# Rescheduling the tile pipeline: PROJ and V0 of the next tile moved ahead, the top MLP moved to the work banks, pool rows reordered

A Trainium2 kernel in raw Bass, reviewed for correctness before it was run.

## The reference

~~~python
import numpy as np
import jax
import jax.numpy as jnp
def _softmax(x, axis=-1):
    return jax.nn.softmax(x, axis=axis)
def _gelu(x):
    return jax.nn.gelu(x, approximate=True)
def _silu(x):
    return jax.nn.silu(x)
def _sigmoid(x):
    return jax.nn.sigmoid(x)
def _layernorm(x, axis=-1, eps=1e-05):
    m = jnp.mean(x, axis=axis, keepdims=True)
    v = jnp.var(x, axis=axis, keepdims=True)
    return (x - m) / jnp.sqrt(v + eps)
def _scatter_add(tgt, idx, src, axis=0):
    return tgt.at[idx].add(src)
def _segment_sum(src, seg, n):
    return jax.ops.segment_sum(src, seg, n)
kernel_name = 'mk_dlrm_tower_d1_rec_r8_57a5f0'
def setup_inputs(seed: int=0):
    np.random.seed(seed)
    _w = jnp.asarray
    def _rec_inputs():
        import jax
        import jax.numpy as jnp
        _tk = jax.random.key(seed)
        dense_ctx = jax.random.normal(jax.random.fold_in(_tk, 190), (1024, 16), jnp.float32)
        ids = jnp.stack([jax.random.randint(jax.random.fold_in(_tk, 200 + f), (1024,), 0, v, jnp.int32) for f, v in enumerate([1250, 1250, 1250, 12500, 12500, 1000, 12500, 1250, 12500, 12500, 1250, 1250, 12500, 1250, 12500, 1250])], axis=1)
        tbl_0 = 0.05 * jax.random.normal(jax.random.fold_in(_tk, 500 + 0), (1250, 256), jnp.float32)
        tbl_1 = 0.05 * jax.random.normal(jax.random.fold_in(_tk, 500 + 1), (1250, 256), jnp.float32)
        tbl_2 = 0.05 * jax.random.normal(jax.random.fold_in(_tk, 500 + 2), (1250, 256), jnp.float32)
        tbl_3 = 0.05 * jax.random.normal(jax.random.fold_in(_tk, 500 + 3), (12500, 256), jnp.float32)
        tbl_4 = 0.05 * jax.random.normal(jax.random.fold_in(_tk, 500 + 4), (12500, 256), jnp.float32)
        tbl_5 = 0.05 * jax.random.normal(jax.random.fold_in(_tk, 500 + 5), (1000, 256), jnp.float32)
        tbl_6 = 0.05 * jax.random.normal(jax.random.fold_in(_tk, 500 + 6), (12500, 256), jnp.float32)
        tbl_7 = 0.05 * jax.random.normal(jax.random.fold_in(_tk, 500 + 7), (1250, 256), jnp.float32)
        tbl_8 = 0.05 * jax.random.normal(jax.random.fold_in(_tk, 500 + 8), (12500, 256), jnp.float32)
        tbl_9 = 0.05 * jax.random.normal(jax.random.fold_in(_tk, 500 + 9), (12500, 256), jnp.float32)
        tbl_10 = 0.05 * jax.random.normal(jax.random.fold_in(_tk, 500 + 10), (1250, 256), jnp.float32)
        tbl_11 = 0.05 * jax.random.normal(jax.random.fold_in(_tk, 500 + 11), (1250, 256), jnp.float32)
        tbl_12 = 0.05 * jax.random.normal(jax.random.fold_in(_tk, 500 + 12), (12500, 256), jnp.float32)
        tbl_13 = 0.05 * jax.random.normal(jax.random.fold_in(_tk, 500 + 13), (1250, 256), jnp.float32)
        tbl_14 = 0.05 * jax.random.normal(jax.random.fold_in(_tk, 500 + 14), (12500, 256), jnp.float32)
        tbl_15 = 0.05 * jax.random.normal(jax.random.fold_in(_tk, 500 + 15), (1250, 256), jnp.float32)
        _rk = jax.random.fold_in(_tk, 7)
        W_top1 = 0.125 * jax.random.normal(jax.random.fold_in(_tk, 801), (64, 512), jnp.float32)
        W_top2 = 0.0441942 * jax.random.normal(jax.random.fold_in(_tk, 802), (512, 256), jnp.float32)
        W_top3 = 0.0625 * jax.random.normal(jax.random.fold_in(_tk, 803), (256, 1), jnp.float32)
        b_top1 = jnp.zeros((512,), jnp.float32)
        b_top2 = jnp.zeros((256,), jnp.float32)
        return (dense_ctx, ids, tbl_0, tbl_1, tbl_2, tbl_3, tbl_4, tbl_5, tbl_6, tbl_7, tbl_8, tbl_9, tbl_10, tbl_11, tbl_12, tbl_13, tbl_14, tbl_15, W_top1, b_top1, W_top2, b_top2, W_top3)
    dense_ctx, ids, tbl_0, tbl_1, tbl_2, tbl_3, tbl_4, tbl_5, tbl_6, tbl_7, tbl_8, tbl_9, tbl_10, tbl_11, tbl_12, tbl_13, tbl_14, tbl_15, W_top1, b_top1, W_top2, b_top2, W_top3 = _rec_inputs()
    def _L0_rec_setup():
        import jax, jax.numpy as jnp
        import numpy as np
        B, F, E = (512, 16, 256)
        N_LAYERS = 3
        key = jax.random.key(seed)
        k1, k2, k3 = jax.random.split(key, 3)
        x = jax.random.normal(k1, (B, F, E), dtype=jnp.float32)
        Ws = jax.random.normal(k2, (N_LAYERS, F, F * F), dtype=jnp.float32) * 0.05
        bs = jax.random.normal(k3, (N_LAYERS, F), dtype=jnp.float32) * 0.05
        return {'x': x, 'Ws': Ws, 'bs': bs}
    _L0_rec_all = _L0_rec_setup()
    _L0_rec_in = {k: v for k, v in _L0_rec_all.items() if k in ('Ws', 'bs')}
    del _L0_rec_all
    return {'dense_ctx': dense_ctx, 'ids': ids, 'tbl_0': tbl_0, 'tbl_1': tbl_1, 'tbl_2': tbl_2, 'tbl_3': tbl_3, 'tbl_4': tbl_4, 'tbl_5': tbl_5, 'tbl_6': tbl_6, 'tbl_7': tbl_7, 'tbl_8': tbl_8, 'tbl_9': tbl_9, 'tbl_10': tbl_10, 'tbl_11': tbl_11, 'tbl_12': tbl_12, 'tbl_13': tbl_13, 'tbl_14': tbl_14, 'tbl_15': tbl_15, 'W_top1': W_top1, 'b_top1': b_top1, 'W_top2': W_top2, 'b_top2': b_top2, 'W_top3': W_top3, 'L0_rec_Ws': _L0_rec_in['Ws'], 'L0_rec_bs': _L0_rec_in['bs']}
def reference(dense_ctx, ids, tbl_0, tbl_1, tbl_2, tbl_3, tbl_4, tbl_5, tbl_6, tbl_7, tbl_8, tbl_9, tbl_10, tbl_11, tbl_12, tbl_13, tbl_14, tbl_15, W_top1, b_top1, W_top2, b_top2, W_top3, L0_rec_Ws, L0_rec_bs):
    import jax
    import jax.numpy as jnp
    def _L0_rec_ref(x, Ws, bs):
        import jax, jax.numpy as jnp
        import numpy as np
        B, F, E = (512, 16, 256)
        N_LAYERS = 3
        B_, F_, E_ = x.shape
        n_layers = Ws.shape[0]
        xk = x
        outs = []
        for i in range(n_layers):
            z = jnp.einsum('bfe,bge->bfge', x, xk).reshape(B_, F_ * F_, E_)
            z = jnp.swapaxes(z, 1, 2)
            z = jnp.einsum('bcl,oc->bol', z, Ws[i]) + bs[i][None, :, None]
            z = jax.nn.relu(z)
            z = jnp.sum(z, axis=-1)
            outs.append(z)
            xk = jnp.broadcast_to(z[:, :, None], (B_, F_, E_))
        return jnp.concatenate(outs, axis=1)
    e = jnp.stack([tbl_0[ids[:, 0]], tbl_1[ids[:, 1]], tbl_2[ids[:, 2]], tbl_3[ids[:, 3]], tbl_4[ids[:, 4]], tbl_5[ids[:, 5]], tbl_6[ids[:, 6]], tbl_7[ids[:, 7]], tbl_8[ids[:, 8]], tbl_9[ids[:, 9]], tbl_10[ids[:, 10]], tbl_11[ids[:, 11]], tbl_12[ids[:, 12]], tbl_13[ids[:, 13]], tbl_14[ids[:, 14]], tbl_15[ids[:, 15]]], axis=1)
    z = _L0_rec_ref(e, L0_rec_Ws, L0_rec_bs)
    z = z.reshape(z.shape[0], -1)
    h = jnp.concatenate([z, dense_ctx], axis=1)
    h = jnp.maximum(h @ W_top1 + b_top1, 0.0)
    h = jnp.maximum(h @ W_top2 + b_top2, 0.0)
    y = h @ W_top3
    return y
_drawn_inputs = setup_inputs
def setup_inputs(seed=0):
    import zlib
    import numpy as np
    out = dict(_drawn_inputs(seed))
    spreads = {'b_top1': (0.0, 2.0), 'b_top2': (0.0, 2.0)}
    factors = {'dense_ctx': 8.0}
    for name, (base, spread) in spreads.items():
        noise = np.random.default_rng([zlib.crc32(name.encode()), seed]).standard_normal(out[name].shape)
        drawn = base * np.exp(spread * noise) if base else spread * noise
        out[name] = jnp.asarray(drawn.astype(out[name].dtype))
    for name, factor in factors.items():
        out[name] = (out[name] * factor).astype(out[name].dtype)
    return out
~~~

## The kernel before

This version passed the check below.

~~~python
import concourse.bass as bass
from concourse import mybir
from contextlib import ExitStack
def dlrm_tower(nc, dense_ctx, ids, tables, W_top1, b_top1, W_top2, b_top2, W_top3, layer_W, layer_b, out):
    fp32 = mybir.dt.float32
    i32 = mybir.dt.int32
    ALU = mybir.AluOpType
    ACT = mybir.ActivationFunctionType
    AX = mybir.AxisListType
    B, F = ids.shape
    L, O, E = layer_W.shape
    T = B // 128
    H = E // 128
    HB = H * 128
    D = dense_ctx.shape[1]
    C1 = W_top1.shape[1] // 128
    C2 = W_top2.shape[1] // 128
    KIN = L * O + D
    G8 = 128 // O
    NP = F // 2
    POOL_ROWS = [(0, 1, 15), (4, 5, 11), (12, 13, 3), (13, 14, 2), (14, 15, 1)]
    VEC_FIELDS = [11, 10, 9, 8, 7, 6, 5, 3, 2, 1]
    QUAD = 4
    RING_1 = 44
    RING = 44
    vec_segments = []
    at = 0
    for f in VEC_FIELDS:
        g, left = f + 1, F - 1 - f
        while left:
            n = min(left, RING_1 - at) if at < RING_1 else left
            vec_segments.append((f, g, n, at if at < RING_1 else at - RING_1, at))
            g, left, at = g + n, left - n, at + n
    VEC_PAIRS = at
    POOL_PAIRS = sum(n for _, _, n in POOL_ROWS)
    assert VEC_PAIRS + POOL_PAIRS == F * (F - 1) // 2 and VEC_PAIRS - RING_1 == RING
    NV = len(vec_segments)
    NPOOL = len(POOL_ROWS)
    VQ, PQ = VEC_PAIRS // QUAD, POOL_PAIRS // QUAD
    V0, PROJ, V1, P0, DIAG, P1, V2, V3, V4, V5 = range(10)
    USES = 10
    SETS = {DIAG: [("d", q) for q in range(4)], V0: [("v", q) for q in range(0, 4)],
            P0: [("p", q) for q in range(0, 4)], V1: [("v", q) for q in range(4, 8)],
            P1: [("p", q) for q in range(4, PQ)], V2: [("v", q) for q in range(8, 12)],
            V3: [("v", q) for q in range(12, 16)], V4: [("v", q) for q in range(16, 20)],
            V5: [("v", q) for q in range(20, VQ)]}
    ORDER = sorted(SETS)
    NS = len(ORDER)
    RELUED = 8
    SQUARES = 2
    FPS = F // SQUARES
    OPERANDS = [5, 4, 3, 2, 1, 0]
    NOP = len(OPERANDS)
    def set_pairs(u):
        return QUAD * len(SETS[u]) // 4
    def last_segment(f_list):
        return max(i for i, s in enumerate(vec_segments) if s[0] in f_list)
    freed_after = [last_segment([f for f in VEC_FIELDS if f // 2 == n]) + 1 for n in OPERANDS]
    def segments_before_quad(q):
        need = QUAD * (q + 1)
        return min(i for i, s in enumerate(vec_segments) if s[4] + s[2] >= need) + 1
    def pool_rows_before_quad(q):
        total = 0
        for i, (_, _, n) in enumerate(POOL_ROWS):
            total += n
            if total >= QUAD * (q + 1):
                return i + 1
    def ring_guard(seg):
        _, _, n, slot, number = seg
        first_turn = number < RING_1
        readers = []
        for u, quads in SETS.items():
            for kind, q in quads:
                if kind != "v":
                    continue
                for s in range(QUAD * q, QUAD * q + QUAD):
                    turn1 = s < RING_1
                    if turn1 != first_turn and slot <= (s if turn1 else s - RING_1) < slot + n:
                        readers.append(u)
        return (1 if first_turn else 0), max(readers) if readers else None
    CH = 4
    OC = O // CH
    def count(per_tile, t, n):
        return per_tile * (t + 2) + n
    ctx = ExitStack()
    with ctx:
        def sb(name, shape, dt=fp32):
            return ctx.enter_context(nc.sbuf_tensor(name, shape, dt))
        def ps(name, shape):
            return ctx.enter_context(nc.psum_tensor(name, shape, fp32))
        def sem(name):
            return ctx.enter_context(nc.semaphore(name))
        ids_sb = sb("ids_sb", [128, 2, F], i32)
        X = [sb(f"X{p}", [128, F, E]) for p in range(2)]
        XT = [sb(f"XT{p}", [128, F, HB]) for p in range(2)]
        vec_pairs = sb("vec_pairs", [128, RING, HB])
        pool_pairs = sb("pool_pairs", [128, POOL_PAIRS, HB])
        squares = sb("squares", [128, F, HB])
        relued = sb("relued", [128, RELUED, 512])
        partial = sb("partial", [128, 4, 128])
        proj = sb("proj", [128, 4, 128])
        cross = sb("cross", [128, O, F * F])
        mlp_in = [sb(f"mlp_in{p}", [128, KIN]) for p in range(2)]
        mlp_inT = sb("mlp_inT", [KIN, 128])
        hidden1 = sb("hidden1", [128, C1, 128])
        hidden2 = sb("hidden2", [128, C2, 128])
        tick_word = sb("tick_word", [1, 1])
        y_row = sb("y_row", [1, 2, 128])
        ident = sb("ident", [128, 128])
        pick_in_32 = sb("pick_in_32", [128, 32])
        spread32 = sb("spread32", [O, 4, 32])
        layer_rows = sb("layer_rows", [L * O, E])
        bias_in = sb("bias_in", [O, 1])
        WT = sb("WT", [128, H, 64])
        bias0 = sb("bias0", [128, 2])
        bias12 = sb("bias12", [128, 2 * O])
        w1 = sb("w1", [KIN, C1, 128])
        w2 = sb("w2", [128, C1, C2 * 128])
        w3 = sb("w3", [128, C2])
        b1 = sb("b1", [128, C1])
        b2 = sb("b2", [128, C2])
        turn_bank = [ps(f"turn_bank{i}", [128, 512]) for i in range(2)]
        operand_bank = [ps(f"operand_bank{i}", [128, 512]) for i in range(2)]
        work_bank = [ps(f"work_bank{i}", [128, 512]) for i in range(2)]
        sum_bank = ps("sum_bank", [128, 512])
        proj_bank = ps("proj_bank", [128, 512])
        z0_ps = sum_bank[:, 0:O]
        mlp_inT_ps = sum_bank[0:KIN, 128:256]
        ids_in = [sem(f"ids_in{p}") for p in range(2)]
        dense_in = [sem(f"dense_in{p}") for p in range(2)]
        y_out = [sem(f"y_out{p}") for p in range(2)]
        gathered = [sem(f"gathered{f}") for f in range(F)]
        weights_in = sem("weights_in")
        mlp_weights_in = sem("mlp_weights_in")
        tick = sem("tick")
        const_pool = sem("const_pool")
        const_vec = sem("const_vec")
        setup_vec = sem("setup_vec")
        setup_pe = sem("setup_pe")
        setup_act = sem("setup_act")
        turned = sem("turned")
        xt_ready = sem("xt_ready")
        operand_ready = sem("operand_ready")
        vec_done = sem("vec_done")
        pool_done = sem("pool_done")
        squared = sem("squared")
        work_filled = sem("work_filled")
        work_drained = sem("work_drained")
        set_summed = sem("set_summed")
        sums_copied = sem("sums_copied")
        z0_ready = sem("z0_ready")
        z0_kept = sem("z0_kept")
        proj_ready = sem("proj_ready")
        crossed = sem("crossed")
        cross_summed = sem("cross_summed")
        mlp_pe = sem("mlp_pe")
        mlp_act = sem("mlp_act")
        MA = C1 + C2 + 2
        block = ctx.enter_context(nc.Block())
        def steps(step):
            step(0, 0, 0, True, True, False)
            with nc_loop[0](0, (T - 2) // 2) as i:
                step(2 * i + 1, 1, i, True, True, True)
                step(2 * i + 2, 0, i, True, True, True)
            step(T - 1, 1, (T - 2) // 2, True, False, True)
            step(T, 0, (T - 2) // 2, False, False, True)
        nc_loop = [None]
        @block.sync
        def _(sp):
            def fetch_ids(t, p, first):
                if not first:
                    sp.wait_ge(turned, NP * (t - 1))
                sp.dma_start(ids_sb[:, p, :], ids[bass.ds(t * 128, 128), :]).then_inc(ids_in[p], 16)
            def fetch_dense(t, p, first):
                if not first:
                    sp.wait_ge(mlp_pe, count(4, t - 2, 1))
                sp.dma_start(mlp_in[p][:, L * O:KIN],
                             dense_ctx[bass.ds(t * 128, 128), :]).then_inc(dense_in[p], 16)
            fetch_ids(0, 0, True)
            fetch_ids(1, 1, True)
            sp.dma_start(layer_rows[:, :], layer_W.rearrange("l o e -> (l o) e")).then_inc(weights_in, 16)
            sp.dma_start(bias12[:, :], layer_b.rearrange("l o -> (l o)")[None, O:L * O]
                         .to_broadcast([128, 2 * O])).then_inc(weights_in, 16)
            with nc.allow_non_contiguous_dma(reason="16 biases, once"):
                sp.dma_start(bias_in[:, :], layer_b[0:1, :].rearrange("l o -> o l")).then_inc(weights_in, 16)
            fetch_dense(0, 0, True)
            fetch_dense(1, 1, True)
            sp.dma_start(w1[:, :, :], W_top1.rearrange("k (c n) -> k c n", n=128)).then_inc(mlp_weights_in, 16)
            sp.dma_start(w2[:, :, :], W_top2.rearrange("(c k) n -> k c n", k=128)).then_inc(mlp_weights_in, 16)
            with nc.allow_non_contiguous_dma(reason="768 biases and 256 weights, once"):
                sp.dma_start(w3[:, :], W_top3.rearrange("(c k) o -> k (c o)", k=128)).then_inc(mlp_weights_in, 16)
                sp.dma_start(b1[:, :], b_top1.rearrange("(c k) -> k c", k=128)).then_inc(mlp_weights_in, 16)
                sp.dma_start(b2[:, :], b_top2.rearrange("(c k) -> k c", k=128)).then_inc(mlp_weights_in, 16)
            fetch_ids(2, 0, False)
            fetch_ids(3, 1, False)
            with sp.Fori(0, (T - 4) // 2) as i:
                fetch_dense(2 * i + 2, 0, False)
                fetch_ids(2 * i + 4, 0, False)
                fetch_dense(2 * i + 3, 1, False)
                fetch_ids(2 * i + 5, 1, False)
            fetch_dense(T - 2, 0, False)
            fetch_dense(T - 1, 1, False)
        @block.gpsimd
        def _(pool):
            def take_waits(n):
                if not (isinstance(n, int) and n == 0):
                    pool.wait_ge(tick, n)
                pool.tensor_tensor(tick_word[:, :], ident[0:1, 0:1], ident[0:1, 0:1], ALU.mult).then_inc(tick, 1)
            def gathers(t, p, k):
                first = isinstance(k, int) and k == 0
                pool.wait_ge(ids_in[p], 16 * (k + 1))
                if not first:
                    for f in range(F):
                        pool.wait_ge(gathered[f], 16 * t)
                    pool.wait_ge(turned, NP * (t - 1))
                    pool.wait_ge(operand_ready, NOP * (t - 2) + OPERANDS.index(F // 4) + 1)
                    take_waits(2 * (t - 2) + 1)
                elif t == 1:
                    for f in range(F):
                        pool.wait_ge(gathered[f], 16)
                for f in reversed(range(F)):
                    if f == F // 2 - 1 and not first:
                        pool.wait_ge(operand_ready, NOP * (t - 1))
                        take_waits(2 * (t - 2) + 2)
                    pool.indirect_dma_start(
                        X[p][:, f, :], None, tables[f][:, :],
                        bass.IndirectOffsetOnAxis(ap=ids_sb[:, p, f:f + 1], axis=0)).then_inc(gathered[f], 16)
            def pairs(t, p):
                at = 0
                pool.wait_ge(xt_ready, NP * (t + 1))
                if not (isinstance(t, int) and t == 0):
                    pool.wait_ge(work_filled, USES * t)
                for f, g, n in POOL_ROWS:
                    pool.tensor_tensor(pool_pairs[:, at:at + n, :],
                                       XT[p][:, f:f + 1, :].to_broadcast([128, n, HB]),
                                       XT[p][:, g:g + n, :], ALU.mult).then_inc(pool_done, 1)
                    at += n
            pool.memset(ident[:, :], 0.0).then_inc(const_pool, 1)
            gathers(0, 0, 0)
            pool.wait_ge(const_pool, 1)
            pool.affine_select(out=ident[:, :], in_=ident[:, :], compare_op=ALU.not_equal, fill=1.0,
                               base=0, pattern=[[-1, 128]], channel_multiplier=1).then_inc(const_pool, 1)
            gathers(1, 1, 0)
            pool.wait_ge(const_pool, 2)
            take_waits(0)
            pairs(0, 0)
            with pool.Fori(0, (T - 2) // 2) as i:
                gathers(2 * i + 2, 0, i + 1)
                pairs(2 * i + 1, 1)
                gathers(2 * i + 3, 1, i + 1)
                pairs(2 * i + 2, 0)
            pairs(T - 1, 1)
        @block.scalar
        def _(act):
            def turn_copy(t, p, n, first=False):
                m = NP - 1 - n
                act.wait_ge(turned, NP * t + m + 1)
                if m == 0 and not first:
                    act.wait_ge(vec_done, NV * (t - 1))
                    act.wait_ge(pool_done, NPOOL * (t - 1))
                    act.wait_ge(squared, SQUARES * (t - 1))
                    act.wait_ge(work_filled, USES * (t - 2) + PROJ + 1)
                act.activation(XT[p][:, 2 * n:2 * n + 2, :], turn_bank[m % 2][:, :], ACT.Copy).then_inc(xt_ready, 1)
            def square(t, p, i, first):
                if i == 0:
                    act.wait_ge(xt_ready, NP * (t + 1))
                    if not first:
                        act.wait_ge(work_filled, USES * (t - 1) + DIAG + 1)
                act.activation(squares[:, i * FPS:(i + 1) * FPS, :], XT[p][:, i * FPS:(i + 1) * FPS, :],
                               ACT.Square).then_inc(squared, 1)
            def relu_set(t, u, first):
                s = ORDER.index(u)
                act.wait_ge(work_filled, USES * t + u + 1)
                if s >= RELUED:
                    act.wait_ge(set_summed, NS * t + s - RELUED + 1)
                elif not first:
                    act.wait_ge(set_summed, NS * t)
                cols = 128 * set_pairs(u)
                twice = u != DIAG
                act.activation(relued[:, s % RELUED, 0:cols], work_bank[u % 2][:, 0:cols], ACT.Relu,
                               bias=bias0[:, 1:2] if twice else bias0[:, 0:1],
                               scale=2.0 if twice else 1.0).then_inc(work_drained, 1)
            def copy_sums(t):
                act.wait_ge(set_summed, NS * (t + 1))
                act.activation(partial[:, :, :], sum_bank[:, :], ACT.Copy).then_inc(sums_copied, 1)
            def copy_proj(t, first):
                act.wait_ge(work_filled, USES * t + PROJ + 1)
                if not first:
                    act.wait_ge(proj_ready, t)
                act.activation(proj[:, :, :], work_bank[PROJ % 2][:, :], ACT.Copy).then_inc(work_drained, 1)
            def sum_cross(t, p, l, c):
                act.wait_ge(crossed, count(2 * CH, t, CH * l + c + 1))
                for o in range(OC * c, OC * c + OC):
                    last = act.activation(cross[:, o, :], cross[:, o, :], ACT.Relu,
                                          bias=bias12[:, O * l + o:O * l + o + 1],
                                          accum_out=mlp_in[p][:, O * (l + 1) + o:O * (l + 1) + o + 1])
                last.then_inc(cross_summed, 1)
            def mlp(t, p, k, part):
                act.wait_ge(mlp_pe, count(4, t, part + 1))
                if part == 0:
                    act.activation(mlp_inT[:, :], mlp_inT_ps, ACT.Copy).then_inc(mlp_act, 1)
                elif part == 1:
                    for c in range(C1):
                        act.activation(hidden1[:, c, :], turn_bank[0][:, c * 128:(c + 1) * 128], ACT.Relu,
                                       bias=b1[:, c:c + 1]).then_inc(mlp_act, 1)
                elif part == 2:
                    for c in range(C2):
                        act.activation(hidden2[:, c, :], turn_bank[1][:, c * 128:(c + 1) * 128], ACT.Relu,
                                       bias=b2[:, c:c + 1]).then_inc(mlp_act, 1)
                else:
                    act.wait_ge(y_out[p], 16 * (k + 1))
                    act.activation(y_row[0:1, p, :], turn_bank[1][0:1, 256:384], ACT.Copy).then_inc(mlp_act, 1)
                    act.wait_ge(mlp_act, count(MA, t, MA))
                    act.dma_start(out[bass.ds(t * 128, 128), :].rearrange("b o -> o b"),
                                  y_row[0:1, p, :]).then_inc(y_out[p], 16)
            def step(t, p, k, front, fetch, back):
                first = isinstance(t, int) and t == 0
                q = 1 - p
                if back:
                    copy_sums(t - 1)
                if front:
                    square(t, p, 0, first)
                if back:
                    sum_cross(t - 1, q, 0, 0)
                    sum_cross(t - 1, q, 0, 1)
                if front:
                    relu_set(t, V0, first)
                if fetch:
                    turn_copy(t + 1, q, 7, first)
                if back:
                    sum_cross(t - 1, q, 0, 2)
                if fetch:
                    turn_copy(t + 1, q, 6)
                if back:
                    sum_cross(t - 1, q, 0, 3)
                if front:
                    copy_proj(t, first)
                if fetch:
                    turn_copy(t + 1, q, 5)
                    turn_copy(t + 1, q, 4)
                if front:
                    square(t, p, 1, first)
                    relu_set(t, V1, first)
                    relu_set(t, P0, first)
                    relu_set(t, DIAG, first)
                    relu_set(t, P1, first)
                    relu_set(t, V2, first)
                for c, n in enumerate((3, 2, 1, 0)):
                    if back:
                        sum_cross(t - 1, q, 1, c)
                    if fetch:
                        turn_copy(t + 1, q, n)
                if back:
                    mlp(t - 1, q, k, 0)
                    mlp(t - 1, q, k, 1)
                    mlp(t - 1, q, k, 2)
                if front:
                    relu_set(t, V3, first)
                if back:
                    mlp(t - 1, q, k, 3)
                if front:
                    relu_set(t, V4, first)
                    relu_set(t, V5, first)
            act.wait_ge(setup_pe, 1)
            act.wait_ge(const_vec, 1)
            for h in range(H):
                act.activation(WT[:, h, 0:O], work_bank[0][:, 48 * h:48 * h + O], ACT.Copy).then_inc(setup_act, 1)
                act.activation(WT[:, h, 2 * O:4 * O], work_bank[0][:, 48 * h + O:48 * h + 3 * O],
                               ACT.Copy).then_inc(setup_act, 1)
            for i in range(2):
                act.activation(bias0[:, i:i + 1], work_bank[0][:, 128:129], ACT.Copy,
                               scale=1.0 + i).then_inc(setup_act, 1)
            act.wait_ge(setup_act, 6)
            act.wait_ge(mlp_weights_in, 80)
            act.nop().then_inc(cross_summed, 2 * 2 * CH)
            act.nop().then_inc(mlp_act, 2 * MA)
            for p in range(2):
                act.nop().then_inc(y_out[p], 16)
            for n in reversed(range(NP)):
                turn_copy(0, 0, n, True)
            nc_loop[0] = act.Fori
            steps(step)
            for p in range(2):
                act.wait_ge(y_out[p], 16 * (T // 2 + 1))
        @block.tensor
        def _(pe):
            def turn(t, p, n, first=False):
                m = NP - 1 - n
                for f in (2 * n + 1, 2 * n):
                    pe.wait_ge(gathered[f], 16 * (t + 1))
                if not (first and m < 2):
                    pe.wait_ge(xt_ready, NP * t + m - 1)
                if m == 0 and not first:
                    pe.wait_ge(mlp_act, count(MA, t - 3, MA))
                for i in range(2):
                    for h in range(H):
                        last = pe.transpose(turn_bank[m % 2][:, 256 * i + 128 * h:256 * i + 128 * h + 128],
                                            X[p][:, 2 * n + i, 128 * h:128 * h + 128], ident[:, :])
                last.then_inc(turned, 1)
            def operand(t, p, m, first=False):
                n = OPERANDS[m]
                if m >= 2:
                    pe.wait_ge(vec_done, NV * t + freed_after[m - 2])
                elif not first:
                    pe.wait_ge(vec_done, NV * (t - 1) + freed_after[NOP - 2 + m])
                for f in (2 * n, 2 * n + 1):
                    pe.wait_ge(gathered[f], 16 * (t + 1))
                for i in range(2):
                    for h in range(H):
                        last = pe.transpose(
                            operand_bank[m % 2][:, 256 * i + 128 * h:256 * i + 128 * h + 128],
                            X[p][:, 2 * n + i, 128 * h:128 * h + 128], ident[:, :])
                last.then_inc(operand_ready, 1)
            def wait_work_bank(t, u, first):
                if not (first and u < 2):
                    pe.wait_ge(work_drained, USES * t + u - 1)
            def contract(t, u, first):
                wait_work_bank(t, u, first)
                for kind in ("v", "p", "d"):
                    quads = [q for k, q in SETS[u] if k == kind]
                    if quads and kind == "v":
                        pe.wait_ge(vec_done, NV * t + segments_before_quad(quads[-1]))
                    elif quads and kind == "p":
                        pe.wait_ge(pool_done, NPOOL * t + pool_rows_before_quad(quads[-1]))
                    elif quads:
                        pe.wait_ge(squared, SQUARES * (t + 1))
                for h in range(H):
                    n = set_pairs(u)
                    for j in range(4):
                        kind, q = SETS[u][n * j // QUAD]
                        slot = QUAD * q + n * j % QUAD
                        if kind == "v" and slot >= RING_1:
                            slot -= RING_1
                        src = {"v": vec_pairs, "p": pool_pairs, "d": squares}[kind]
                        last = pe.matmul(work_bank[u % 2][32 * j:32 * j + 32, 0:128 * n], WT[:, h, 0:32],
                                         src[:, slot:slot + n, 128 * h:128 * h + 128],
                                         start=(h == 0), stop=(h == H - 1))
                last.then_inc(work_filled, 1)
            def add_sets(t, uses, first):
                s = ORDER.index(uses[-1])
                pe.wait_ge(work_drained, USES * t + uses[-1] + 1)
                if uses[0] == ORDER[0] and not first:
                    pe.wait_ge(mlp_act, count(MA, t - 1, 1))
                for u in uses:
                    s = ORDER.index(u)
                    j = s % 4
                    cols = 128 * set_pairs(u)
                    pe.matmul(sum_bank[32 * j:32 * j + 32, 0:cols], pick_in_32[:, :], relued[:, s % RELUED, 0:cols],
                              start=(s < 4), stop=(s + 4 >= NS)).then_inc(set_summed, 1)
            def project(t, p, first):
                wait_work_bank(t, PROJ, first)
                pe.wait_ge(xt_ready, NP * (t + 1))
                for h in range(H):
                    for j in range(4):
                        last = pe.matmul(work_bank[PROJ % 2][32 * j:32 * j + 32, :], WT[:, h, 32:64],
                                         XT[p][:, 4 * j:4 * j + 4, 128 * h:128 * h + 128],
                                         start=(h == 0), stop=(h == H - 1))
                last.then_inc(work_filled, 1)
            def turn_proj(t):
                pe.wait_ge(work_drained, USES * t + PROJ + 1)
                pe.wait_ge(crossed, count(2 * CH, t - 1, 2 * CH))
                for i in range(4):
                    last = pe.transpose(proj_bank[:, 128 * i:128 * i + 128], proj[:, i, :], ident[:, :])
                last.then_inc(proj_ready, 1)
            def finish_z0(t):
                pe.wait_ge(sums_copied, t + 1)
                pe.wait_ge(z0_kept, count(1, t - 1, 1))
                for k in range(4):
                    last = pe.matmul(z0_ps, partial[:, k, :], pick_in_32[:, 0:O], start=(k == 0), stop=(k == 3))
                last.then_inc(z0_ready, 1)
            def mlp(t, p, k, part):
                if part == 0:
                    pe.wait_ge(cross_summed, count(2 * CH, t, 2 * CH))
                    pe.wait_ge(z0_kept, count(1, t, 1))
                    pe.wait_ge(dense_in[p], 16 * (k + 1))
                    pe.matmul(mlp_inT_ps, mlp_in[p][:, :], ident[:, :], start=True, stop=True).then_inc(mlp_pe, 1)
                elif part == 1:
                    pe.wait_ge(mlp_act, count(MA, t, 1))
                    pe.wait_ge(xt_ready, NP * T if isinstance(t, int) and t >= T - 2 else NP * (t + 3))
                    for c in range(C1):
                        last = pe.matmul(turn_bank[0][:, c * 128:(c + 1) * 128], w1[:, c, :], mlp_inT[:, :],
                                         start=True, stop=True)
                    last.then_inc(mlp_pe, 1)
                elif part == 2:
                    pe.wait_ge(mlp_act, count(MA, t, 1 + C1))
                    for m in range(C2):
                        for c in range(C1):
                            last = pe.matmul(turn_bank[1][:, m * 128:(m + 1) * 128], w2[:, c, m * 128:(m + 1) * 128],
                                             hidden1[:, c, :], start=(c == 0), stop=(c == C1 - 1))
                    last.then_inc(mlp_pe, 1)
                else:
                    pe.wait_ge(mlp_act, count(MA, t, 1 + C1 + C2))
                    for m in range(C2):
                        last = pe.matmul(turn_bank[1][0:1, 256:384], w3[:, m:m + 1], hidden2[:, m, :],
                                         start=(m == 0), stop=(m == C2 - 1))
                    last.then_inc(mlp_pe, 1)
            def step(t, p, k, front, fetch, back):
                first = isinstance(t, int) and t == 0
                q = 1 - p
                if back:
                    finish_z0(t - 1)
                if front and not first:
                    operand(t, p, 2)
                if front:
                    contract(t, V0, first)
                if front and not first:
                    operand(t, p, 3)
                if fetch:
                    turn(t + 1, q, 7)
                if front:
                    project(t, p, first)
                if fetch:
                    turn(t + 1, q, 6)
                    turn(t + 1, q, 5)
                    turn(t + 1, q, 4)
                if front:
                    contract(t, V1, first)
                    operand(t, p, 4)
                    contract(t, P0, first)
                    contract(t, DIAG, first)
                    contract(t, P1, first)
                    contract(t, V2, first)
                if fetch:
                    turn(t + 1, q, 3)
                if front:
                    operand(t, p, 5)
                    turn_proj(t)
                if fetch:
                    turn(t + 1, q, 2)
                    turn(t + 1, q, 1)
                    turn(t + 1, q, 0)
                if back:
                    mlp(t - 1, q, k, 0)
                    mlp(t - 1, q, k, 1)
                if fetch:
                    operand(t + 1, q, 0)
                if back:
                    mlp(t - 1, q, k, 2)
                if front:
                    contract(t, V3, first)
                    add_sets(t, (V0, V1, P0, DIAG), first)
                if back:
                    mlp(t - 1, q, k, 3)
                if front:
                    contract(t, V4, first)
                if fetch:
                    operand(t + 1, q, 1)
                if front:
                    contract(t, V5, first)
                    add_sets(t, (P1, V2, V3, V4), first)
                    add_sets(t, (V5,), first)
            pe.wait_ge(const_pool, 2)
            pe.wait_ge(const_vec, 1)
            pe.wait_ge(weights_in, 48)
            for h in range(H):
                pe.transpose(work_bank[0][:, 48 * h:48 * h + 48], layer_rows[:, 128 * h:128 * h + 128],
                             ident[0:L * O, 0:L * O])
            pe.matmul(work_bank[0][:, 128:129], spread32[:, :, :], bias_in[:, :], start=True,
                      stop=True).then_inc(setup_pe, 1)
            pe.nop().then_inc(mlp_pe, 2 * 4)
            pe.wait_ge(setup_act, 6)
            for n in reversed(range(NP)):
                turn(0, 0, n, True)
                if n in OPERANDS[0:4]:
                    operand(0, 0, OPERANDS.index(n), True)
            pe.wait_ge(mlp_weights_in, 80)
            nc_loop[0] = pe.Fori
            steps(step)
        @block.vector
        def _(vec):
            def segments(t, p, fields, first):
                for i, seg in enumerate(vec_segments):
                    f, g, n, slot, _ = seg
                    if f not in fields:
                        continue
                    m = OPERANDS.index(f // 2)
                    vec.wait_ge(operand_ready, NOP * t + m + 1)
                    vec.wait_ge(xt_ready, NP * t + NP - (g // 2))
                    back, use = ring_guard(seg)
                    if use is not None and not (first and back):
                        vec.wait_ge(work_filled, USES * (t - back) + use + 1)
                    col = 256 * (f % 2)
                    vec.tensor_tensor(vec_pairs[:, slot:slot + n, :],
                                      operand_bank[m % 2][:, None, col:col + HB].to_broadcast([128, n, HB]),
                                      XT[p][:, g:g + n, :], ALU.mult).then_inc(vec_done, 1)
            def keep_z0(t, p):
                vec.wait_ge(z0_ready, t + 1)
                vec.wait_ge(mlp_pe, count(4, t - 2, 1))
                vec.tensor_copy(mlp_in[p][:, 0:O], z0_ps).then_inc(z0_kept, 1)
            def cross_products(t, p, l):
                if l == 0:
                    vec.wait_ge(z0_kept, count(1, t, 1))
                    vec.wait_ge(proj_ready, t + 1)
                    vec.wait_ge(cross_summed, count(2 * CH, t - 1, 2 * CH))
                else:
                    vec.wait_ge(cross_summed, count(2 * CH, t, CH))
                z = mlp_in[p][:, None, O * l:O * l + O, None].to_broadcast([128, OC, O, F])
                P = proj_bank[:, :].rearrange("p (x l o) -> p l o x", l=2, o=O)
                for c in range(CH):
                    vec.tensor_tensor(cross[:, OC * c:OC * c + OC, :].rearrange("p o (g x) -> p o g x", x=F),
                                      z, P[:, l, OC * c:OC * c + OC, None, :].to_broadcast([128, OC, O, F]),
                                      ALU.mult).then_inc(crossed, 1)
            def step(t, p, k, front, fetch, back):
                first = isinstance(t, int) and t == 0
                if front:
                    segments(t, p, (11, 10, 9, 8), first)
                if back:
                    keep_z0(t - 1, 1 - p)
                    cross_products(t - 1, 1 - p, 0)
                if front:
                    segments(t, p, (7, 6, 5), first)
                if back:
                    cross_products(t - 1, 1 - p, 1)
                if front:
                    segments(t, p, (3, 2, 1), first)
            vec.memset(WT[:, :, :], 0.0).then_inc(setup_vec, 1)
            vec.wait_ge(const_pool, 2)
            vec.tensor_reduce(pick_in_32[:, :], ident[:, :].rearrange("p (j c) -> p c j", c=32),
                              AX.X, ALU.add).then_inc(setup_vec, 1)
            vec.tensor_copy(spread32[:, :, :], ident[0:O, None, 0:32].to_broadcast([O, 4, 32])).then_inc(setup_vec, 1)
            vec.wait_ge(setup_vec, 3)
            vec.nop().then_inc(const_vec, 1)
            vec.nop().then_inc(z0_kept, 2)
            vec.nop().then_inc(crossed, 2 * 2 * CH)
            nc_loop[0] = vec.Fori
            steps(step)
_TABLES = [f"tbl_{f}" for f in range(16)]
_INS = ["dense_ctx", "ids"] + _TABLES + ["W_top1", "b_top1", "W_top2", "b_top2", "W_top3", "L0_rec_Ws", "L0_rec_bs"]
_OUTS = [((1024, 1), "float32")]
def kernel(**inputs):
    import numpy as _np
    import concourse.bacc as _bacc
    from concourse import mybir as _mybir
    from concourse.bass_utils import run_bass_kernel_spmd as _run
    nc = _bacc.Bacc("TRN2", target_bir_lowering=False, num_devices=1)
    arrays, args = {}, {}
    for name in _INS:
        a = _np.ascontiguousarray(inputs[name])
        arrays[f"in_{name}"] = a
        args[name] = nc.dram_tensor(f"in_{name}", a.shape, _mybir.dt.from_np(a.dtype), kind="ExternalInput").ap()
    shape, dtype = _OUTS[0]
    y = nc.dram_tensor("out_y", shape, _mybir.dt.from_np(_np.dtype(dtype)), kind="ExternalOutput").ap()
    dlrm_tower(nc, args["dense_ctx"], args["ids"], [args[n] for n in _TABLES], args["W_top1"], args["b_top1"],
               args["W_top2"], args["b_top2"], args["W_top3"], args["L0_rec_Ws"], args["L0_rec_bs"], y)
    r = _run(nc, [arrays], core_ids=[0])
    return r.results[0]["out_y"]
~~~

## The change

The change removes stalls from the software pipeline. The projection, the first vector set and the first half of the squares for tile t+1 are now done at the end of step t. The z0 reduction and the layer-0 cross sums are done in their own tile's step, while the top MLP runs at the end of the following step. The MLP's PSUM outputs move from `turn_bank` to `work_bank`, in the gap between the drain of PROJ/V0 and the refill by V1/P0. The pool rows are reordered so that each can start once the transposed fields it needs have arrived.

~~~diff
--- before.py
+++ after.py
@@ -17,9 +17,9 @@
     C2 = W_top2.shape[1] // 128
     KIN = L * O + D
     G8 = 128 // O
     NP = F // 2
-    POOL_ROWS = [(0, 1, 15), (4, 5, 11), (12, 13, 3), (13, 14, 2), (14, 15, 1)]
+    POOL_ROWS = [(14, 15, 1), (13, 14, 2), (12, 13, 3), (4, 5, 11), (0, 1, 15)]
     VEC_FIELDS = [11, 10, 9, 8, 7, 6, 5, 3, 2, 1]
     QUAD = 4
     RING_1 = 44
     RING = 44
@@ -36,9 +36,9 @@
     assert VEC_PAIRS + POOL_PAIRS == F * (F - 1) // 2 and VEC_PAIRS - RING_1 == RING
     NV = len(vec_segments)
     NPOOL = len(POOL_ROWS)
     VQ, PQ = VEC_PAIRS // QUAD, POOL_PAIRS // QUAD
-    V0, PROJ, V1, P0, DIAG, P1, V2, V3, V4, V5 = range(10)
+    PROJ, V0, V1, P0, DIAG, P1, V2, V3, V4, V5 = range(10)
     USES = 10
     SETS = {DIAG: [("d", q) for q in range(4)], V0: [("v", q) for q in range(0, 4)],
             P0: [("p", q) for q in range(0, 4)], V1: [("v", q) for q in range(4, 8)],
             P1: [("p", q) for q in range(4, PQ)], V2: [("v", q) for q in range(8, 12)],
@@ -226,21 +226,21 @@
                         X[p][:, f, :], None, tables[f][:, :],
                         bass.IndirectOffsetOnAxis(ap=ids_sb[:, p, f:f + 1], axis=0)).then_inc(gathered[f], 16)
             def pairs(t, p):
                 at = 0
-                pool.wait_ge(xt_ready, NP * (t + 1))
                 if not (isinstance(t, int) and t == 0):
-                    pool.wait_ge(work_filled, USES * t)
+                    pool.wait_ge(work_filled, USES * (t - 1) + P1 + 1)
                 for f, g, n in POOL_ROWS:
+                    pool.wait_ge(xt_ready, NP * t + NP - f // 2)
                     pool.tensor_tensor(pool_pairs[:, at:at + n, :],
                                        XT[p][:, f:f + 1, :].to_broadcast([128, n, HB]),
                                        XT[p][:, g:g + n, :], ALU.mult).then_inc(pool_done, 1)
                     at += n
             pool.memset(ident[:, :], 0.0).then_inc(const_pool, 1)
-            gathers(0, 0, 0)
             pool.wait_ge(const_pool, 1)
             pool.affine_select(out=ident[:, :], in_=ident[:, :], compare_op=ALU.not_equal, fill=1.0,
                                base=0, pattern=[[-1, 128]], channel_multiplier=1).then_inc(const_pool, 1)
+            gathers(0, 0, 0)
             gathers(1, 1, 0)
             pool.wait_ge(const_pool, 2)
             take_waits(0)
             pairs(0, 0)
@@ -300,68 +300,57 @@
                 if part == 0:
                     act.activation(mlp_inT[:, :], mlp_inT_ps, ACT.Copy).then_inc(mlp_act, 1)
                 elif part == 1:
                     for c in range(C1):
-                        act.activation(hidden1[:, c, :], turn_bank[0][:, c * 128:(c + 1) * 128], ACT.Relu,
+                        act.activation(hidden1[:, c, :], work_bank[0][:, c * 128:(c + 1) * 128], ACT.Relu,
                                        bias=b1[:, c:c + 1]).then_inc(mlp_act, 1)
                 elif part == 2:
                     for c in range(C2):
-                        act.activation(hidden2[:, c, :], turn_bank[1][:, c * 128:(c + 1) * 128], ACT.Relu,
+                        act.activation(hidden2[:, c, :], work_bank[1][:, c * 128:(c + 1) * 128], ACT.Relu,
                                        bias=b2[:, c:c + 1]).then_inc(mlp_act, 1)
                 else:
                     act.wait_ge(y_out[p], 16 * (k + 1))
-                    act.activation(y_row[0:1, p, :], turn_bank[1][0:1, 256:384], ACT.Copy).then_inc(mlp_act, 1)
+                    act.activation(y_row[0:1, p, :], work_bank[1][0:1, 256:384], ACT.Copy).then_inc(mlp_act, 1)
                     act.wait_ge(mlp_act, count(MA, t, MA))
                     act.dma_start(out[bass.ds(t * 128, 128), :].rearrange("b o -> o b"),
                                   y_row[0:1, p, :]).then_inc(y_out[p], 16)
             def step(t, p, k, front, fetch, back):
                 first = isinstance(t, int) and t == 0
                 q = 1 - p
-                if back:
-                    copy_sums(t - 1)
-                if front:
-                    square(t, p, 0, first)
-                if back:
-                    sum_cross(t - 1, q, 0, 0)
-                    sum_cross(t - 1, q, 0, 1)
-                if front:
-                    relu_set(t, V0, first)
                 if fetch:
                     turn_copy(t + 1, q, 7, first)
-                if back:
-                    sum_cross(t - 1, q, 0, 2)
-                if fetch:
                     turn_copy(t + 1, q, 6)
-                if back:
-                    sum_cross(t - 1, q, 0, 3)
-                if front:
-                    copy_proj(t, first)
-                if fetch:
-                    turn_copy(t + 1, q, 5)
-                    turn_copy(t + 1, q, 4)
                 if front:
                     square(t, p, 1, first)
-                    relu_set(t, V1, first)
-                    relu_set(t, P0, first)
-                    relu_set(t, DIAG, first)
-                    relu_set(t, P1, first)
-                    relu_set(t, V2, first)
-                for c, n in enumerate((3, 2, 1, 0)):
+                    for u in (V1, P0, DIAG, P1, V2):
+                        relu_set(t, u, first)
+                for c, n in enumerate((5, 4, 3, 2)):
                     if back:
                         sum_cross(t - 1, q, 1, c)
                     if fetch:
                         turn_copy(t + 1, q, n)
-                if back:
-                    mlp(t - 1, q, k, 0)
-                    mlp(t - 1, q, k, 1)
-                    mlp(t - 1, q, k, 2)
+                if fetch:
+                    turn_copy(t + 1, q, 1)
+                    turn_copy(t + 1, q, 0)
                 if front:
                     relu_set(t, V3, first)
-                if back:
-                    mlp(t - 1, q, k, 3)
+                if fetch:
+                    square(t + 1, q, 0, False)
                 if front:
                     relu_set(t, V4, first)
                     relu_set(t, V5, first)
+                    copy_sums(t)
+                if fetch:
+                    copy_proj(t + 1, False)
+                if front:
+                    sum_cross(t, p, 0, 0)
+                if fetch:
+                    relu_set(t + 1, V0, False)
+                for part in range(4):
+                    if back:
+                        mlp(t - 1, q, k, part)
+                    if front and part < 3:
+                        sum_cross(t, p, 0, part + 1)
             act.wait_ge(setup_pe, 1)
             act.wait_ge(const_vec, 1)
             for h in range(H):
                 act.activation(WT[:, h, 0:O], work_bank[0][:, 48 * h:48 * h + O], ACT.Copy).then_inc(setup_act, 1)
@@ -370,15 +359,18 @@
             for i in range(2):
                 act.activation(bias0[:, i:i + 1], work_bank[0][:, 128:129], ACT.Copy,
                                scale=1.0 + i).then_inc(setup_act, 1)
             act.wait_ge(setup_act, 6)
-            act.wait_ge(mlp_weights_in, 80)
             act.nop().then_inc(cross_summed, 2 * 2 * CH)
             act.nop().then_inc(mlp_act, 2 * MA)
             for p in range(2):
                 act.nop().then_inc(y_out[p], 16)
             for n in reversed(range(NP)):
                 turn_copy(0, 0, n, True)
+            square(0, 0, 0, True)
+            copy_proj(0, True)
+            relu_set(0, V0, True)
+            act.wait_ge(mlp_weights_in, 80)
             nc_loop[0] = act.Fori
             steps(step)
             for p in range(2):
                 act.wait_ge(y_out[p], 16 * (T // 2 + 1))
@@ -389,10 +381,8 @@
                 for f in (2 * n + 1, 2 * n):
                     pe.wait_ge(gathered[f], 16 * (t + 1))
                 if not (first and m < 2):
                     pe.wait_ge(xt_ready, NP * t + m - 1)
-                if m == 0 and not first:
-                    pe.wait_ge(mlp_act, count(MA, t - 3, MA))
                 for i in range(2):
                     for h in range(H):
                         last = pe.transpose(turn_bank[m % 2][:, 256 * i + 128 * h:256 * i + 128 * h + 128],
                                             X[p][:, 2 * n + i, 128 * h:128 * h + 128], ident[:, :])
@@ -413,8 +403,12 @@
                 last.then_inc(operand_ready, 1)
             def wait_work_bank(t, u, first):
                 if not (first and u < 2):
                     pe.wait_ge(work_drained, USES * t + u - 1)
+                if u == V1:
+                    pe.wait_ge(mlp_act, count(MA, t - 2, 1 + C1))
+                if u == P0:
+                    pe.wait_ge(mlp_act, count(MA, t - 2, MA))
             def contract(t, u, first):
                 wait_work_bank(t, u, first)
                 for kind in ("v", "p", "d"):
                     quads = [q for k, q in SETS[u] if k == kind]
@@ -439,9 +433,9 @@
             def add_sets(t, uses, first):
                 s = ORDER.index(uses[-1])
                 pe.wait_ge(work_drained, USES * t + uses[-1] + 1)
                 if uses[0] == ORDER[0] and not first:
-                    pe.wait_ge(mlp_act, count(MA, t - 1, 1))
+                    pe.wait_ge(mlp_act, count(MA, t - 2, 1))
                 for u in uses:
                     s = ORDER.index(u)
                     j = s % 4
                     cols = 128 * set_pairs(u)
@@ -467,89 +461,95 @@
                 pe.wait_ge(z0_kept, count(1, t - 1, 1))
                 for k in range(4):
                     last = pe.matmul(z0_ps, partial[:, k, :], pick_in_32[:, 0:O], start=(k == 0), stop=(k == 3))
                 last.then_inc(z0_ready, 1)
+            def last_tile(t):
+                return isinstance(t, int) and t == T - 1
+            def near_end(t):
+                return isinstance(t, int) and t >= T - 2
             def mlp(t, p, k, part):
                 if part == 0:
                     pe.wait_ge(cross_summed, count(2 * CH, t, 2 * CH))
-                    pe.wait_ge(z0_kept, count(1, t, 1))
+                    pe.wait_ge(z0_kept, count(1, t, 1 if last_tile(t) else 2))
                     pe.wait_ge(dense_in[p], 16 * (k + 1))
                     pe.matmul(mlp_inT_ps, mlp_in[p][:, :], ident[:, :], start=True, stop=True).then_inc(mlp_pe, 1)
                 elif part == 1:
                     pe.wait_ge(mlp_act, count(MA, t, 1))
-                    pe.wait_ge(xt_ready, NP * T if isinstance(t, int) and t >= T - 2 else NP * (t + 3))
+                    pe.wait_ge(work_drained, USES * T if near_end(t) else USES * (t + 2) + PROJ + 1)
                     for c in range(C1):
-                        last = pe.matmul(turn_bank[0][:, c * 128:(c + 1) * 128], w1[:, c, :], mlp_inT[:, :],
+                        last = pe.matmul(work_bank[0][:, c * 128:(c + 1) * 128], w1[:, c, :], mlp_inT[:, :],
                                          start=True, stop=True)
                     last.then_inc(mlp_pe, 1)
                 elif part == 2:
                     pe.wait_ge(mlp_act, count(MA, t, 1 + C1))
+                    pe.wait_ge(work_drained, USES * T if near_end(t) else USES * (t + 2) + V0 + 1)
                     for m in range(C2):
                         for c in range(C1):
-                            last = pe.matmul(turn_bank[1][:, m * 128:(m + 1) * 128], w2[:, c, m * 128:(m + 1) * 128],
+                            last = pe.matmul(work_bank[1][:, m * 128:(m + 1) * 128], w2[:, c, m * 128:(m + 1) * 128],
                                              hidden1[:, c, :], start=(c == 0), stop=(c == C1 - 1))
                     last.then_inc(mlp_pe, 1)
                 else:
                     pe.wait_ge(mlp_act, count(MA, t, 1 + C1 + C2))
                     for m in range(C2):
-                        last = pe.matmul(turn_bank[1][0:1, 256:384], w3[:, m:m + 1], hidden2[:, m, :],
+                        last = pe.matmul(work_bank[1][0:1, 256:384], w3[:, m:m + 1], hidden2[:, m, :],
                                          start=(m == 0), stop=(m == C2 - 1))
                     last.then_inc(mlp_pe, 1)
             def step(t, p, k, front, fetch, back):
                 first = isinstance(t, int) and t == 0
                 q = 1 - p
-                if back:
-                    finish_z0(t - 1)
-                if front and not first:
-                    operand(t, p, 2)
-                if front:
-                    contract(t, V0, first)
-                if front and not first:
-                    operand(t, p, 3)
                 if fetch:
                     turn(t + 1, q, 7)
-                if front:
-                    project(t, p, first)
-                if fetch:
                     turn(t + 1, q, 6)
-                    turn(t + 1, q, 5)
-                    turn(t + 1, q, 4)
                 if front:
                     contract(t, V1, first)
                     operand(t, p, 4)
                     contract(t, P0, first)
+                if fetch:
+                    turn(t + 1, q, 5)
+                if front:
                     contract(t, DIAG, first)
                     contract(t, P1, first)
                     contract(t, V2, first)
                 if fetch:
+                    turn(t + 1, q, 4)
+                if front:
+                    operand(t, p, 5)
+                if fetch:
                     turn(t + 1, q, 3)
                 if front:
-                    operand(t, p, 5)
                     turn_proj(t)
                 if fetch:
                     turn(t + 1, q, 2)
                     turn(t + 1, q, 1)
                     turn(t + 1, q, 0)
-                if back:
-                    mlp(t - 1, q, k, 0)
-                    mlp(t - 1, q, k, 1)
+                if front:
+                    contract(t, V3, first)
                 if fetch:
                     operand(t + 1, q, 0)
-                if back:
-                    mlp(t - 1, q, k, 2)
-                if front:
-                    contract(t, V3, first)
+                if front:
                     add_sets(t, (V0, V1, P0, DIAG), first)
-                if back:
-                    mlp(t - 1, q, k, 3)
+                if fetch:
+                    operand(t + 1, q, 1)
                 if front:
                     contract(t, V4, first)
-                if fetch:
-                    operand(t + 1, q, 1)
-                if front:
                     contract(t, V5, first)
                     add_sets(t, (P1, V2, V3, V4), first)
                     add_sets(t, (V5,), first)
+                if fetch:
+                    operand(t + 1, q, 2)
+                if front:
+                    finish_z0(t)
+                if fetch:
+                    project(t + 1, q, False)
+                    contract(t + 1, V0, False)
+                if back:
+                    mlp(t - 1, q, k, 0)
+                if fetch:
+                    operand(t + 1, q, 3)
+                if back:
+                    mlp(t - 1, q, k, 1)
+                    mlp(t - 1, q, k, 2)
+                    mlp(t - 1, q, k, 3)
             pe.wait_ge(const_pool, 2)
             pe.wait_ge(const_vec, 1)
             pe.wait_ge(weights_in, 48)
             for h in range(H):
@@ -562,8 +562,10 @@
             for n in reversed(range(NP)):
                 turn(0, 0, n, True)
                 if n in OPERANDS[0:4]:
                     operand(0, 0, OPERANDS.index(n), True)
+            project(0, 0, True)
+            contract(0, V0, True)
             pe.wait_ge(mlp_weights_in, 80)
             nc_loop[0] = pe.Fori
             steps(step)
         @block.vector
~~~

## The check

The check is the build for the chip, then a run in the instruction-level simulator with its race detector on. The run must end, and the outputs must be finite and agree with the reference within bounds. The ways it can end:

A. it passes
B. a data race: two accesses to the same memory (SBUF, PSUM or DRAM) that nothing orders, a PSUM bank conflict among them
C. a semaphore race: a wait that different increments can meet, or an increment or clear that is not ordered with a wait and can change what the wait sees
D. deadlock or hang: instructions wait on each other for ever, whether the build finds the cycle, the simulator stops, or the run times out
E. NaN or inf turns up in an output or on the way
F. wrong values: finite, but they differ from the reference by more than the check allows
G. a read of memory that was never written or still holds another tile's data, or an access out of bounds
H. the build refuses the kernel: no space, an operand or instruction that the hardware rules do not allow, or a check of the builder such as low-precision accumulation
I. the chip stops the program with an error

## The review, before the run

Sizes: T=8, NV=11, NPOOL=5, USES=10, NS=9, MA=8. Uses are now PROJ=0, V0=1, V1=2, P0=3 up to V5=9, with even uses in `work_bank[0]` and odd ones in `work_bank[1]`.

**work_bank (most changed).** PE fills PROJ, V0 in the prologue, then V1..V5 and the next tile's PROJ, V0 in each step. ACT drains in the same order, so `USES*t+u+1` names one use on both `work_filled` and `work_drained`. The general guard `USES*t+u-1` is the previous use of the same bank.
- MLP part 1 of tile s runs in step s+1 and waits for `USES*(t+2)+PROJ+1`, so bank 0 is empty. Part 2 waits for `+V0+1`, so bank 1 is empty.
- V1 of tile s+2 waits for `count(MA, t-2, 1+C1)`, and P0 for `count(MA, t-2, MA)`. These cover hidden1 and then hidden2/y.
- For t=0 and 1 the thresholds are 5, 13 and 8, 16, all met by the initial 16.
- Tiles 6 and 7 use `USES*T`=80, the exact total. Tile 7's part 1 also follows all of tile 6's MLP through `mlp_act`≥73.

**sum_bank (least trusted).** The order is add_sets(t), copy_sums, finish_z0, keep_z0(t), mlp(t-1) part 0, its ACT copy, add_sets(t+1).
- Part 0 waits for `z0_kept` at `count(1,t,2)`, which is keep_z0 of the following tile. Tile 7 waits for 1, as no later tile exists.
- add_sets now waits for `count(MA, t-2, 1)`, which matches the MLP's new place.
- At t=1 no earlier MLP exists and the threshold 9 is already met. The z0 read of tile 0 is still ordered. VectorE waits for `z0_kept` in `cross_products`, then runs fields 7 and 6 of tile 1, and contract(1,V1) waits for 6 segments of tile 1 on `vec_done`.
- The start flags per quadrant are unchanged and every group reopens with start.

**turn_bank.** The MLP no longer uses it, so dropping the `mlp_act` wait in `turn` is sound. `NP*t+m-1` remains the guard.

**squares.** ACT's order is half 0 of t+1 in step t, then half 1 in step t+1. Half 0 waits for DIAG(t), and DIAG waits for 2(t+1).

**XT and pool_pairs.**
- The row waits `NP*t+NP-f//2` come to 1, 2, 2, 6, 8 copies. Each covers every field of its row, since copying descends.
- P0 needs 16 pairs, hence four rows (1+2+3+11=17). P1 needs all five.
- `USES*(t-1)+P1+1` follows both readers of `pool_pairs`.
- Pair order cannot change the sum, because one W serves all pairs.

**Ring.** The guards recompute with the new numbers. Field 5's second part waits for V0(t), 3 and 2 for V1, 1 for V2. First-turn segments wait for V2..V5 of t-1.

**relued, partial, proj, cross, mlp_in.**
- relu V0(t+1) waits for NS*(t+1), issued before that contract.
- copy_proj(t+1) waits for turn_proj(t).
- `partial` is protected by set_summed from after finish_z0(t-1).
- `cross_summed` stays in the order (t,0), (t,1), (t+1,0).
- keep_z0(t) waits until mlp(t-2) part 0 has read `mlp_in`.

**Deadlock.**
- ACT's sum_cross(t,0,0) waits for VectorE's step t+1, which needs operands 0 and 1 of t+1, V2..V4(t) and finish_z0(t). PE issues all of these before project(t+1) and without waiting for that ACT step.
- PE's mlp(t-1) part 0 needs keep_z0(t), which does not need operand 3, issued after it.
- contract(t,V1) needs field 6, which needs operand 2 from step t-1.
- turn 3 needs copy 5, behind sum_cross(t-1,1,0), which needs only fields 7, 6, 5.
- gathers(t+1) precede pairs(t) and of the operands need only tile t-1's. `fetch_dense` waits for an MLP two steps ahead of the gather it blocks.
- Step 7 without fetch and step 8 with back alone also close.

**Other.** Setup's reads of `work_bank[0]` finish before project(0) through `setup_act`≥6. The `mlp_weights_in` waits on ACT and PE still precede the first MLP. Shapes, SBUF size, semaphores and arithmetic are unchanged.

Chances: A 86%, B 5%, C 1%, D 4%, E 0.5%, F 2%, G 0.5%, H 1%, I 0%.

Forecast: A

## The result

The version passed the check.

## Which parts matter

Each of these was run through the same check:

- the change without its part at lines 21 to 239 (from `POOL_ROWS = [(0, 1, 15), (4, 5, 11), (12, 13, 3), (13, 14, 2), (14, 15`) of the kernel before: failed with a data race ("RaceCondition: Single-core race (core 0) / WRITE(X0) without proper synchronization with prior op WRITE(X0) that updates gathered15 to 16, but this WRITE only waited on gathered15 >= 0. Both are SDMA packets (numbered per (queue, engine) ring, over the whole run, in the order their producers registered them): prior is packets on SWDGE queue 0 (qPoolDynamic) engines 0,1,2,3,4,5,6,7,8,9,10,11,12,13,14,15 (#0 on engine 0); current is packets on SWDGE queue 0 (qPoolDynamic) engines 0,1,2,3,4,5,6,7,8,9,10,11,12,13,14,15 (#16 on engine 0): same ring (engine 0)")

## Why

The full change passed, so the orderings below held in the simulator. What each guard prevents is derived from the code unless a run is named.

**First gathers.** The only run with a part left out concerns this move. The part ends at line 239, the old `gathers(0, 0, 0)`. The new `gathers(0, 0, 0)` is inserted after the `affine_select`, below that line.

Undoing only lines 21 to 239 therefore leaves two calls. In `gathers`, `k == 0` skips the first wait block, and `elif t == 1` waits on `gathered[f]` only for tile 1. The second call for tile 0 then rewrites X0 with no wait on `gathered15`.

The message says the same: "this WRITE only waited on gathered15 >= 0". Its packet numbers #0 and #16 fit one full call of 16 gathers followed by a second. In the full version the call occurs once. It reads nothing from `ident`, so running it after the `affine_select` is harmless.

**Work banks.** PE fills and ACT drains in one order: PROJ, V0, V1 to V5. PROJ=0 and V0=1 match it, so each count names one use.
- MLP part 1 of tile s waits for `USES * (t + 2) + PROJ + 1` and part 2 for `+ V0 + 1`, so each bank is empty when the MLP enters.
- V1 of tile s+2 waits for `count(MA, t - 2, 1 + C1)`, after the hidden1 reads of bank 0. P0 waits for `count(MA, t - 2, MA)`, after the y copy out of bank 1.
- Without its `mlp_act` wait, P0's other waits would let it overwrite the y row in bank 1 before ACT copies it (not run). V1's wait repeats one that PE already made: MLP part 2 of tile s, earlier in PE's program, waits for the same count.

**Sum bank.** `add_sets(t)` now waits for `count(MA, t - 2, 1)`. In code order, PE's `add_sets` of step t stands before `mlp(t - 1, q, k, 0)` at the end of that step.

Had the old `t - 1` stayed, tile 1 would need `mlp_act` at 17. Only 16 are preset, and the 17th comes from a copy that needs that later PE matmul. PE would wait on its own later instruction: a deadlock (not run).

Part 0 of tile t-1 also waits for `z0_kept` at t+3, that is, 2 preset plus `keep_z0` of tiles 0 to t. With the old 1 it could write `mlp_inT_ps` while VectorE still reads `z0_ps` of tile t in the same bank (not run). The last tile has no successor, so `last_tile` lowers the wait to 10, which is the exact total.

The z0 read is ordered before the next tile's `add_sets` through VectorE's program. `cross_products` waits for `z0_kept`, fields 7 and 6 follow, and V1 needs 6 segments of that tile.

**Pool rows.** The waits `NP * t + NP - f // 2` give 1, 2, 2, 6 and 8 copies. Each covers all fields of its row, since the copies descend from pair 7. `USES * (t - 1) + P1 + 1` comes after both readers of `pool_pairs`.

**What is not settled.** The failing run stops at the doubled gather. It says nothing about the row order, the PROJ/V0 numbering or the new waits in `pairs`. No guard was removed alone.

## On a chip

The pass leaves open how the dense completion increments from several engines behave: the Trainium skill's "VectorE: DVE Perf Modes" warns of a trn2 deadlock under high-rate semaphore increments, and here several engines signal on completion, VectorE after every data instruction. No chip run is shown, so neither that nor the gain in speed is known.

## The review in hindsight

The forecast was right. The deciding step was counting the `work_bank` thresholds against the new use order, together with the `sum_bank` chain. That included the hard case at tile 1, where `mlp_act` is already met and the z0 read is ordered through VectorE's program and V1's wait for 6 segments. The count for the last tile was also checked.

There is one real gap. The review never mentions that `gathers(0, 0, 0)` moved below the `affine_select`, and this is the only place where a run with a part left out failed. Checking it takes one look. The call must occur once, because `k == 0` skips every wait on `gathered[f]` for tile 0, and the gathers do not touch `ident`. Leaving it out did not change the forecast.

`sum_bank` was named least trusted, and no run shown tests that choice.

## What to carry to other kernels

When a call that omits its waits on the first trip is moved, check that the old place is gone: here, the run that put the old call back beside the new one, among other lines, ended in a write-write race on X0. When work moves to another step of a pipeline, recount each absolute threshold from the new issue order, first and last tile included. Before taking a run with a part left out as evidence about that whole part, see whether it merely left a moved line in twice.
